# Hand-synchronised five-engine fp32 kernel for the whole window-attention block: depthwise taps split between PE and DVE, pipelined linear attention, and a batched 5x5 value convolution staged through all PSUM banks

A Trainium2 kernel in raw Bass, reviewed for correctness before it was run.

## The reference

~~~python
import numpy as np
import jax
import jax.numpy as jnp
def _softmax(x, axis=-1):
    return jax.nn.softmax(x, axis=axis)
def _gelu(x):
    return jax.nn.gelu(x, approximate=True)
def _silu(x):
    return jax.nn.silu(x)
def _sigmoid(x):
    return jax.nn.sigmoid(x)
def _layernorm(x, axis=-1, eps=1e-05):
    m = jnp.mean(x, axis=axis, keepdims=True)
    v = jnp.var(x, axis=axis, keepdims=True)
    return (x - m) / jnp.sqrt(v + eps)
def _scatter_add(tgt, idx, src, axis=0):
    return tgt.at[idx].add(src)
def _segment_sum(src, seg, n):
    return jax.ops.segment_sum(src, seg, n)
kernel_name = 'mk_conv_seq_d1_conv_nchw256_r4_8e952e'
def setup_inputs(seed: int=0):
    np.random.seed(seed)
    _w = jnp.asarray
    def _rec_inputs():
        import jax
        import jax.numpy as jnp
        _gk = jax.random.key(seed)
        x = -0.000125 + 0.9999 * jax.random.normal(jax.random.fold_in(_gk, 1), (32, 64, 16, 16), jnp.float32)
        return x
    x = _rec_inputs()
    def _L0_conv_setup():
        import jax, jax.numpy as jnp
        from jax import lax
        import numpy as np
        WR = 7
        NH = 4
        FF = 3.0
        def _conv_bn(x, w, s, b, groups=1):
            y = lax.conv_general_dilated(x, w, (1, 1), 'SAME', dimension_numbers=('NCHW', 'OIHW', 'NCHW'), feature_group_count=groups)
            return y * s[None, :, None, None] + b[None, :, None, None]
        def _ffn(x, w1, s1, b1, w2, s2, b2):
            return _conv_bn(jax.nn.relu(_conv_bn(x, w1, s1, b1)), w2, s2, b2)
        def _focus(t):
            n0 = jnp.linalg.norm(t, axis=-1, keepdims=True)
            tp = t ** FF
            return tp / jnp.linalg.norm(tp, axis=-1, keepdims=True) * n0
        def _attn(xw, wq, wkv, pos, scale_p, dwc_w, dwc_b, proj_w, proj_b):
            Bw, N, C = xw.shape
            hd = C // NH
            q = xw @ wq.T
            kv = xw @ wkv.T
            k, v = (kv[..., :C], kv[..., C:])
            k = k + pos
            sc = jax.nn.softplus(scale_p)
            q = (jax.nn.relu(q) + 1e-06) / sc
            k = (jax.nn.relu(k) + 1e-06) / sc
            q, k = (_focus(q), _focus(k))
            heads = lambda t: t.reshape(Bw, N, NH, hd).transpose(0, 2, 1, 3).reshape(Bw * NH, N, hd)
            q, k, v = (heads(q), heads(k), heads(v))
            z = 1.0 / (jnp.einsum('bic,bc->bi', q, k.sum(axis=1)) + 1e-06)
            if N * N * (hd + hd) > hd * hd * (N + N):
                kv2 = jnp.einsum('bjc,bjd->bcd', k, v)
                y = jnp.einsum('bic,bcd,bi->bid', q, kv2, z)
            else:
                qk = jnp.einsum('bic,bjc->bij', q, k)
                y = jnp.einsum('bij,bjd,bi->bid', qk, v, z)
            num = int(round(N ** 0.5))
            fm = v.reshape(-1, num, num, hd).transpose(0, 3, 1, 2)
            fm = lax.conv_general_dilated(fm, dwc_w, (1, 1), 'SAME', dimension_numbers=('NCHW', 'OIHW', 'NCHW'), feature_group_count=hd)
            fm = fm + dwc_b[None, :, None, None]
            y = y + fm.transpose(0, 2, 3, 1).reshape(-1, N, hd)
            y = y.reshape(Bw, NH, N, hd).transpose(0, 2, 1, 3).reshape(Bw, N, C)
            return y @ proj_w.T + proj_b
        def _windowed_attn(x, wq, wkv, pos, scale_p, dwc_w, dwc_b, proj_w, proj_b):
            B, C, H, W = x.shape
            xh = x.transpose(0, 2, 3, 1)
            pb, pr = (-H % WR, -W % WR)
            xh = jnp.pad(xh, ((0, 0), (0, pb), (0, pr), (0, 0)))
            pH, pW = (H + pb, W + pr)
            nH, nW = (pH // WR, pW // WR)
            xw = xh.reshape(B, nH, WR, nW, WR, C).transpose(0, 1, 3, 2, 4, 5)
            xw = xw.reshape(B * nH * nW, WR * WR, C)
            xw = _attn(xw, wq, wkv, pos, scale_p, dwc_w, dwc_b, proj_w, proj_b)
            xh = xw.reshape(B, nH, nW, WR, WR, C).transpose(0, 1, 3, 2, 4, 5).reshape(B, pH, pW, C)
            return xh[:, :H, :W].transpose(0, 3, 1, 2)
        def _forward(x, dw0_w, dw0_s, dw0_b, f0_w1, f0_s1, f0_b1, f0_w2, f0_s2, f0_b2, wq, wkv, pos, scale_p, dwc_w, dwc_b, proj_w, proj_b, dw1_w, dw1_s, dw1_b, f1_w1, f1_s1, f1_b1, f1_w2, f1_s2, f1_b2):
            C = x.shape[1]
            x = x + _conv_bn(x, dw0_w, dw0_s, dw0_b, groups=C)
            x = x + _ffn(x, f0_w1, f0_s1, f0_b1, f0_w2, f0_s2, f0_b2)
            x = x + _windowed_attn(x, wq, wkv, pos, scale_p, dwc_w, dwc_b, proj_w, proj_b)
            x = x + _conv_bn(x, dw1_w, dw1_s, dw1_b, groups=C)
            x = x + _ffn(x, f1_w1, f1_s1, f1_b1, f1_w2, f1_s2, f1_b2)
            return x
        key = jax.random.key(seed)
        ks = iter(jax.random.split(key, 32))
        rn = lambda shape, s=0.02: jax.random.normal(next(ks), shape, jnp.float32) * s
        C, H, B = (64, 16, 32)
        hid, hd = (2 * C, C // NH)
        d = {'x': jax.random.normal(next(ks), (B, C, H, H), jnp.float32)}
        d.update(dw0_w=rn((C, 1, 3, 3)), dw0_s=jnp.ones(C), dw0_b=jnp.zeros(C))
        d.update(f0_w1=rn((hid, C, 1, 1)), f0_s1=jnp.ones(hid), f0_b1=jnp.zeros(hid), f0_w2=rn((C, hid, 1, 1)), f0_s2=jnp.ones(C), f0_b2=jnp.zeros(C))
        d.update(wq=rn((C, C)), wkv=rn((2 * C, C)), pos=rn((1, WR * WR, C)), scale_p=rn((1, 1, C)), dwc_w=rn((hd, 1, 5, 5)), dwc_b=jnp.zeros(hd), proj_w=rn((C, C)), proj_b=jnp.zeros(C))
        d.update(dw1_w=rn((C, 1, 3, 3)), dw1_s=jnp.ones(C), dw1_b=jnp.zeros(C))
        d.update(f1_w1=rn((hid, C, 1, 1)), f1_s1=jnp.ones(hid), f1_b1=jnp.zeros(hid), f1_w2=rn((C, hid, 1, 1)), f1_s2=jnp.ones(C), f1_b2=jnp.zeros(C))
        return d
    _L0_conv_all = _L0_conv_setup()
    _L0_conv_in = {k: v for k, v in _L0_conv_all.items() if k in ('dw0_w', 'dw0_s', 'dw0_b', 'f0_w1', 'f0_s1', 'f0_b1', 'f0_w2', 'f0_s2', 'f0_b2', 'wq', 'wkv', 'pos', 'scale_p', 'dwc_w', 'dwc_b', 'proj_w', 'proj_b', 'dw1_w', 'dw1_s', 'dw1_b', 'f1_w1', 'f1_s1', 'f1_b1', 'f1_w2', 'f1_s2', 'f1_b2')}
    del _L0_conv_all
    return {'x': x, 'L0_conv_dw0_w': _L0_conv_in['dw0_w'], 'L0_conv_dw0_s': _L0_conv_in['dw0_s'], 'L0_conv_dw0_b': _L0_conv_in['dw0_b'], 'L0_conv_f0_w1': _L0_conv_in['f0_w1'], 'L0_conv_f0_s1': _L0_conv_in['f0_s1'], 'L0_conv_f0_b1': _L0_conv_in['f0_b1'], 'L0_conv_f0_w2': _L0_conv_in['f0_w2'], 'L0_conv_f0_s2': _L0_conv_in['f0_s2'], 'L0_conv_f0_b2': _L0_conv_in['f0_b2'], 'L0_conv_wq': _L0_conv_in['wq'], 'L0_conv_wkv': _L0_conv_in['wkv'], 'L0_conv_pos': _L0_conv_in['pos'], 'L0_conv_scale_p': _L0_conv_in['scale_p'], 'L0_conv_dwc_w': _L0_conv_in['dwc_w'], 'L0_conv_dwc_b': _L0_conv_in['dwc_b'], 'L0_conv_proj_w': _L0_conv_in['proj_w'], 'L0_conv_proj_b': _L0_conv_in['proj_b'], 'L0_conv_dw1_w': _L0_conv_in['dw1_w'], 'L0_conv_dw1_s': _L0_conv_in['dw1_s'], 'L0_conv_dw1_b': _L0_conv_in['dw1_b'], 'L0_conv_f1_w1': _L0_conv_in['f1_w1'], 'L0_conv_f1_s1': _L0_conv_in['f1_s1'], 'L0_conv_f1_b1': _L0_conv_in['f1_b1'], 'L0_conv_f1_w2': _L0_conv_in['f1_w2'], 'L0_conv_f1_s2': _L0_conv_in['f1_s2'], 'L0_conv_f1_b2': _L0_conv_in['f1_b2']}
def reference(x, L0_conv_dw0_w, L0_conv_dw0_s, L0_conv_dw0_b, L0_conv_f0_w1, L0_conv_f0_s1, L0_conv_f0_b1, L0_conv_f0_w2, L0_conv_f0_s2, L0_conv_f0_b2, L0_conv_wq, L0_conv_wkv, L0_conv_pos, L0_conv_scale_p, L0_conv_dwc_w, L0_conv_dwc_b, L0_conv_proj_w, L0_conv_proj_b, L0_conv_dw1_w, L0_conv_dw1_s, L0_conv_dw1_b, L0_conv_f1_w1, L0_conv_f1_s1, L0_conv_f1_b1, L0_conv_f1_w2, L0_conv_f1_s2, L0_conv_f1_b2):
    import jax
    import jax.numpy as jnp
    def _L0_conv_ref(x, dw0_w, dw0_s, dw0_b, f0_w1, f0_s1, f0_b1, f0_w2, f0_s2, f0_b2, wq, wkv, pos, scale_p, dwc_w, dwc_b, proj_w, proj_b, dw1_w, dw1_s, dw1_b, f1_w1, f1_s1, f1_b1, f1_w2, f1_s2, f1_b2):
        import jax, jax.numpy as jnp
        from jax import lax
        import numpy as np
        WR = 7
        NH = 4
        FF = 3.0
        def _conv_bn(x, w, s, b, groups=1):
            y = lax.conv_general_dilated(x, w, (1, 1), 'SAME', dimension_numbers=('NCHW', 'OIHW', 'NCHW'), feature_group_count=groups)
            return y * s[None, :, None, None] + b[None, :, None, None]
        def _ffn(x, w1, s1, b1, w2, s2, b2):
            return _conv_bn(jax.nn.relu(_conv_bn(x, w1, s1, b1)), w2, s2, b2)
        def _focus(t):
            n0 = jnp.linalg.norm(t, axis=-1, keepdims=True)
            tp = t ** FF
            return tp / jnp.linalg.norm(tp, axis=-1, keepdims=True) * n0
        def _attn(xw, wq, wkv, pos, scale_p, dwc_w, dwc_b, proj_w, proj_b):
            Bw, N, C = xw.shape
            hd = C // NH
            q = xw @ wq.T
            kv = xw @ wkv.T
            k, v = (kv[..., :C], kv[..., C:])
            k = k + pos
            sc = jax.nn.softplus(scale_p)
            q = (jax.nn.relu(q) + 1e-06) / sc
            k = (jax.nn.relu(k) + 1e-06) / sc
            q, k = (_focus(q), _focus(k))
            heads = lambda t: t.reshape(Bw, N, NH, hd).transpose(0, 2, 1, 3).reshape(Bw * NH, N, hd)
            q, k, v = (heads(q), heads(k), heads(v))
            z = 1.0 / (jnp.einsum('bic,bc->bi', q, k.sum(axis=1)) + 1e-06)
            if N * N * (hd + hd) > hd * hd * (N + N):
                kv2 = jnp.einsum('bjc,bjd->bcd', k, v)
                y = jnp.einsum('bic,bcd,bi->bid', q, kv2, z)
            else:
                qk = jnp.einsum('bic,bjc->bij', q, k)
                y = jnp.einsum('bij,bjd,bi->bid', qk, v, z)
            num = int(round(N ** 0.5))
            fm = v.reshape(-1, num, num, hd).transpose(0, 3, 1, 2)
            fm = lax.conv_general_dilated(fm, dwc_w, (1, 1), 'SAME', dimension_numbers=('NCHW', 'OIHW', 'NCHW'), feature_group_count=hd)
            fm = fm + dwc_b[None, :, None, None]
            y = y + fm.transpose(0, 2, 3, 1).reshape(-1, N, hd)
            y = y.reshape(Bw, NH, N, hd).transpose(0, 2, 1, 3).reshape(Bw, N, C)
            return y @ proj_w.T + proj_b
        def _windowed_attn(x, wq, wkv, pos, scale_p, dwc_w, dwc_b, proj_w, proj_b):
            B, C, H, W = x.shape
            xh = x.transpose(0, 2, 3, 1)
            pb, pr = (-H % WR, -W % WR)
            xh = jnp.pad(xh, ((0, 0), (0, pb), (0, pr), (0, 0)))
            pH, pW = (H + pb, W + pr)
            nH, nW = (pH // WR, pW // WR)
            xw = xh.reshape(B, nH, WR, nW, WR, C).transpose(0, 1, 3, 2, 4, 5)
            xw = xw.reshape(B * nH * nW, WR * WR, C)
            xw = _attn(xw, wq, wkv, pos, scale_p, dwc_w, dwc_b, proj_w, proj_b)
            xh = xw.reshape(B, nH, nW, WR, WR, C).transpose(0, 1, 3, 2, 4, 5).reshape(B, pH, pW, C)
            return xh[:, :H, :W].transpose(0, 3, 1, 2)
        def _forward(x, dw0_w, dw0_s, dw0_b, f0_w1, f0_s1, f0_b1, f0_w2, f0_s2, f0_b2, wq, wkv, pos, scale_p, dwc_w, dwc_b, proj_w, proj_b, dw1_w, dw1_s, dw1_b, f1_w1, f1_s1, f1_b1, f1_w2, f1_s2, f1_b2):
            C = x.shape[1]
            x = x + _conv_bn(x, dw0_w, dw0_s, dw0_b, groups=C)
            x = x + _ffn(x, f0_w1, f0_s1, f0_b1, f0_w2, f0_s2, f0_b2)
            x = x + _windowed_attn(x, wq, wkv, pos, scale_p, dwc_w, dwc_b, proj_w, proj_b)
            x = x + _conv_bn(x, dw1_w, dw1_s, dw1_b, groups=C)
            x = x + _ffn(x, f1_w1, f1_s1, f1_b1, f1_w2, f1_s2, f1_b2)
            return x
        return _forward(x, dw0_w, dw0_s, dw0_b, f0_w1, f0_s1, f0_b1, f0_w2, f0_s2, f0_b2, wq, wkv, pos, scale_p, dwc_w, dwc_b, proj_w, proj_b, dw1_w, dw1_s, dw1_b, f1_w1, f1_s1, f1_b1, f1_w2, f1_s2, f1_b2)
    def _gn(v, G=32, eps=1e-05):
        B_, C_, H_, W_ = v.shape
        g = v.reshape(B_, G, C_ // G, H_, W_)
        m = jnp.mean(g, axis=(2, 3, 4), keepdims=True)
        s = jnp.var(g, axis=(2, 3, 4), keepdims=True)
        return ((g - m) / jnp.sqrt(s + eps)).reshape(v.shape)
    def _ln_c(v, eps=1e-06):
        m = jnp.mean(v, axis=1, keepdims=True)
        s = jnp.var(v, axis=1, keepdims=True)
        return (v - m) / jnp.sqrt(s + eps)
    def _ln_t(v, eps=1e-05):
        m = jnp.mean(v, axis=-1, keepdims=True)
        s = jnp.var(v, axis=-1, keepdims=True)
        return (v - m) / jnp.sqrt(s + eps)
    def _to_tokens(v):
        B_, C_, H_, W_ = v.shape
        return v.reshape(B_, C_, H_ * W_).transpose(0, 2, 1)
    def _from_tokens(t, like):
        B_, C_, H_, W_ = like.shape
        return t.transpose(0, 2, 1).reshape(B_, C_, H_, W_)
    x = _L0_conv_ref(x, L0_conv_dw0_w, L0_conv_dw0_s, L0_conv_dw0_b, L0_conv_f0_w1, L0_conv_f0_s1, L0_conv_f0_b1, L0_conv_f0_w2, L0_conv_f0_s2, L0_conv_f0_b2, L0_conv_wq, L0_conv_wkv, L0_conv_pos, L0_conv_scale_p, L0_conv_dwc_w, L0_conv_dwc_b, L0_conv_proj_w, L0_conv_proj_b, L0_conv_dw1_w, L0_conv_dw1_s, L0_conv_dw1_b, L0_conv_f1_w1, L0_conv_f1_s1, L0_conv_f1_b1, L0_conv_f1_w2, L0_conv_f1_s2, L0_conv_f1_b2)
    return x
_drawn_inputs = setup_inputs
def setup_inputs(seed=0):
    import zlib
    import numpy as np
    out = dict(_drawn_inputs(seed))
    spreads = {'L0_conv_dw0_s': (1.0, 0.6),
     'L0_conv_dw0_b': (0.0, 0.1),
     'L0_conv_f0_s1': (1.0, 0.6),
     'L0_conv_f0_b1': (0.0, 0.457),
     'L0_conv_f0_s2': (1.0, 0.6),
     'L0_conv_f0_b2': (0.0, 0.1),
     'L0_conv_dwc_b': (0.0, 0.535),
     'L0_conv_proj_b': (0.0, 0.1),
     'L0_conv_dw1_s': (1.0, 0.6),
     'L0_conv_dw1_b': (0.0, 0.1),
     'L0_conv_f1_s1': (1.0, 0.6),
     'L0_conv_f1_b1': (0.0, 0.531),
     'L0_conv_f1_s2': (1.0, 0.6),
     'L0_conv_f1_b2': (0.0, 0.1)}
    factors = {'L0_conv_wq': 8.0,
     'L0_conv_wkv': 6.137,
     'L0_conv_pos': 8.0,
     'L0_conv_scale_p': 8.0,
     'L0_conv_dwc_w': 8.0,
     'L0_conv_proj_w': 3.438}
    for name, (base, spread) in spreads.items():
        noise = np.random.default_rng([zlib.crc32(name.encode()), seed]).standard_normal(out[name].shape)
        drawn = base * np.exp(spread * noise) if base else spread * noise
        out[name] = jnp.asarray(drawn.astype(out[name].dtype))
    for name, factor in factors.items():
        out[name] = (out[name] * factor).astype(out[name].dtype)
    return out
~~~

## The kernel

A first version; none has passed the check yet.

The kernel runs the whole block (depthwise conv, FFN, focused linear window attention, depthwise conv, FFN) for 32 images in one launch, with four images per group and eight groups. Activations stay in SBUF, and each group's attention overlaps the next group's convolution and FFN. Window masks, padded-token key sums and the 5x5 depthwise filter are expressed as matmuls against small constant matrices. The value convolution is done once for all groups after the attention loop, spread over all eight PSUM banks and evacuated by DVE and ACT in turn.

~~~python
from contextlib import ExitStack
import numpy as np
import concourse.bass as bass
from concourse import mybir
F32 = mybir.dt.float32
ALU = mybir.AluOpType
ACT = mybir.ActivationFunctionType
AX_X = mybir.AxisListType.X
B, C, HW, HID = 32, 64, 16, 128
NH, HD, WR = 4, 16, 7
PX = HW * HW
NG = 8
GP = 2
GC = GP * PX
TOK = WR * HW
NT = 5
TC = 2 * C
PITCH = HW + 1
PROWS = 2 * HW + 1
PADDED = 3 + (PROWS + 2) * PITCH
EPS = 1e-6
CONSTS = [("ident", 128), ("mask_band", 128), ("mask_bot", 128), ("bot_sel", 64), ("head_mask", 64),
          ("win_band", 3), ("win_bot", 6), ("pos_sel", 256), ("pad_sel", 256), ("s1", WR * 35)]
WEIGHTS = [("dw0w", 9), ("dw0s", 1), ("dw0b", 1), ("dw1w", 9), ("dw1s", 1), ("dw1b", 1),
           ("f0b1", 1), ("f0s1", 1), ("f0b2", 1), ("f0s2", 1), ("f1b1", 1), ("f1s1", 1), ("f1b2", 1), ("f1s2", 1),
           ("scale", 1), ("dwcb", 1), ("projb", 1), ("dwcw", 16), ("pos", 64),
           ("w1_0", 128), ("w1_1", 128), ("w2_0", 128), ("w2_1", 128), ("wqk", 128), ("wv", 128), ("proj", 128)]
def columns(table):
    at, out = 0, {}
    for name, n in table:
        out[name] = (at, at + n)
        at += n
    return out, at
CCOL, CTOT = columns(CONSTS)
WCOL, WTOT = columns(WEIGHTS)
def shape_constants():
    c = np.zeros((128, CTOT), np.float32)
    def put(name):
        a, b = CCOL[name]
        return c[:, a:b]
    put("ident")[:] = np.eye(128)
    tok = np.arange(128)
    band_ok = tok < TOK
    wx = np.minimum(tok % HW // WR, 2)
    n_band = tok // HW * WR + tok % HW - WR * wx
    pair, low = tok // 64, tok % 64
    bot_ok = low >= 32
    n_bot = (low // HW - 2) * WR + tok % HW - WR * wx
    same = wx[:, None] == wx[None]
    put("mask_band")[:] = same & band_ok[:, None] & band_ok[None]
    put("mask_bot")[:] = same & bot_ok[:, None] & bot_ok[None] & (pair[:, None] == pair[None])
    real = np.flatnonzero(bot_ok)
    put("bot_sel")[real, np.arange(64)] = 1
    put("head_mask")[:] = (tok[:, None] % C // HD) == (np.arange(C)[None] % NH)
    put("win_band")[:] = (wx[:, None] == np.arange(3)[None]) & band_ok[:, None]
    for j in range(2):
        put("win_bot")[:, 3 * j:3 * j + 3] = (wx[:, None] == np.arange(3)[None]) & (bot_ok & (pair == j))[:, None]
    for k, (n_of, ok) in enumerate([(n_band, band_ok), (n_bot, bot_ok)]):
        for p in np.flatnonzero(ok):
            put("pos_sel")[n_of[p], 128 * k + p] = 1
            for n in range(WR * WR):
                if (wx[p] == 2 and n % WR >= 2) or (k == 1 and n // WR >= 2):
                    put("pad_sel")[n, 128 * k + p] = 1
    s1 = put("s1").reshape(128, WR, 35)
    for dy in range(5):
        for dx in range(5):
            for y_out in range(WR):
                y_in = y_out + dy - 2
                if 0 <= y_in < WR:
                    s1[dy * 5 + dx, y_out, y_in * 5 + dx] = 1
    s2 = np.zeros((35, HW, TOK), np.float32)
    for y in range(WR):
        for dx in range(5):
            for x_out in range(HW):
                x_in = x_out + dx - 2
                if 0 <= x_in < HW and min(x_in // WR, 2) == min(x_out // WR, 2):
                    s2[y * 5 + dx, x_out, y * HW + x_in] = 1
    return c, s2.reshape(35, HW * TOK)
class Count:
    def __init__(self, sem):
        self.sem, self.n = sem, 0
    def mark(self, ins):
        ins.then_inc(self.sem, 1)
        self.n += 1
        return self.n
def window_block_kernel(nc, x, weights, consts, s2_in, out):
    PE_TAPS = [[0, 2], [0, 2, 6]]
    TAPS = [[t for t in range(9) if t not in PE_TAPS[s]] for s in range(2)]
    x_v = x.rearrange("(g j a) c h w -> g (a c) j (h w)", j=GP, a=2)
    out_v = out.rearrange("(g j a) c h w -> g (a c) j (h w)", j=GP, a=2)
    with ExitStack() as ctx:
        def sb(name, *shape):
            return ctx.enter_context(nc.sbuf_tensor(name, list(shape), F32))
        def sem(name):
            return ctx.enter_context(nc.semaphore(name))
        ps = ctx.enter_context(nc.psum_tensor("ps", [128, 8 * 512], F32))
        def bank(k, n=1):
            return ps[:, 512 * k:512 * (k + n)]
        P_DW, P_H, P_QK, P_V = 0, 1, 3, 6
        cst = sb("cst", 128, CTOT)
        wts = sb("wts", 128, WTOT)
        s2 = sb("s2", 35, HW * TOK)
        def cc(name, p=128):
            a, b = CCOL[name]
            return cst[0:p, a:b]
        def ww(name, p=128):
            a, b = WCOL[name]
            return wts[0:p, a:b]
        ident = cc("ident")
        xin = sb("xin", 128, NG, GC)
        xp = sb("xp", 128, 2, PADDED)
        acc = sb("acc", 128, 2, PROWS * HW)
        x1 = sb("x1", 128, 2, GC)
        hid = sb("hid", 128, 2, 2, GC)
        x2 = sb("x2", 128, NG, GC)
        dwf = sb("dwf", 128, 2, 9)
        diag = sb("diag", 128, 5, 128)
        w1s = sb("w1s", 128, 2, 128)
        w2s = sb("w2s", 64, 2, 128)
        w1t = sb("w1t", 128, 2, 2, 128)
        w2t = sb("w2t", 128, 2, C)
        wqks = sb("wqks", 128, 128)
        wqk = sb("wqk_bd", 128, 4, C)
        wv = sb("wv_bd", 128, 2, C)
        projt = sb("projt", 128, 2, C)
        projc = sb("projc", 128, 1)
        sp = sb("sp", 128, 12)
        inv = sb("inv", 128, 1)
        dinv = sb("dinv", 64, 64)
        ones = sb("ones", 64, 128)
        bc = sb("bc", 128, C)
        etile = sb("etile", 128, 2, C)
        pose = sb("pose", 128, NT, 2, C)
        kpad = sb("kpad", 49, 6, C)
        kpn = sb("kpn", 49, 4)
        padrhs = sb("padrhs", 49, 8, C)
        tqk = sb("tqk", 128, 2, NT, 2 * TC)
        kraw = sb("kraw", 128, NT, TC)
        sq = sb("sq", 128, NT, 2 * TC)
        t3 = sb("t3", 128, 2, NT, 2 * TC)
        s6 = sb("s6", 128, NT, 2 * TC)
        nrm = sb("nrm", 128, 4, 20)
        foc = sb("foc", 128, 2, 20)
        kf = sb("kf", 128, NT, TC)
        vband = sb("vband", 128, NG, 8, C)
        vbot = sb("vbot", 128, NG, 2, C)
        vmb = sb("vmb", 128, 3, 8, C)
        vmt = sb("vmt", 128, 6, 2, C)
        kv = sb("kv", 128, 18, C)
        prod = sb("prod", 128, NT, TC)
        den = sb("den", 128, 5, 40)
        q2 = sb("q2", 128, NT, TC)
        qt = sb("qt", 128, GP, PX)
        y = sb("y", 128, NG, GC)
        rrow = sb("rrow", 35, WR, HD)
        tband = sb("tband", TOK, HD, TOK)
        tbot = sb("tbot", 128, HD, 64)
        fmband = sb("fmband", TOK, NG * 8, C)
        fmbot = kv[0:64, 0:NG * 2, :]
        w_in, c_in, s2_arrived = sem("w_in"), sem("c_in"), sem("s2_arrived")
        x_in = [sem(f"x_in{g}") for g in range(NG)]
        zeroed = sem("zeroed")
        xp_ready, dw_ps, x1_ready = sem("xp_ready"), sem("dw_ps"), sem("x1_ready")
        h_ps, h_ready, f_ps, res_ready = sem("h_ps"), sem("h_ready"), sem("f_ps"), sem("res_ready")
        qk_ps, v_ps, tq_ready, kraw_ready, tk_ready = sem("qk_ps"), sem("v_ps"), sem("tq_ready"), sem("kraw_ready"), sem("tk_ready")
        krelu_ready = sem("krelu_ready")
        sq_ready, t3_ready, s6_ready = sem("sq_ready"), sem("t3_ready"), sem("s6_ready")
        ratio_ready, foc_ready, kf_ready = sem("ratio_ready"), sem("foc_ready"), sem("kf_ready")
        v_ready, vm_ready = sem("v_ready"), sem("vm_ready")
        kv_ps, kv_ready, ks_ps, prod_ready, q2_ready = sem("kv_ps"), sem("kv_ready"), sem("ks_ps"), sem("prod_ready"), sem("q2_ready")
        qt_ps, qt_ready, y_ps, y_ready = sem("qt_ps"), sem("qt_ready"), sem("y_ps"), sem("y_ready")
        fm_ps, fm_ready = sem("fm_ps"), sem("fm_ready")
        tp_ps, ysum_ready, pj_ps = sem("tp_ps"), sem("ysum_ready"), sem("pj_ps")
        stored = sem("stored")
        act_set, pe_set, dve_set = sem("act_set"), sem("pe_set"), sem("dve_set")
        dve_step = sem("dve_step")
        NFM = 10
        block = ctx.enter_context(nc.Block())
        def padded(m):
            v = xp[:, m % 2, 1 + PITCH:1 + PITCH + GP * (HW + 1) * PITCH]
            return v.rearrange("p (j h w) -> p j h w", j=GP, w=PITCH)[:, :, 0:HW, 0:HW]
        def tap_rows(m, tap):
            dy, dx = tap // 3 - 1, tap % 3 - 1
            at = 1 + (1 + dy) * PITCH + dx
            return xp[:, m % 2, at:at + PROWS * PITCH].rearrange("p (r w) -> p r w", w=PITCH)[:, :, 0:HW]
        def fm_chunk(c):
            if c < 8:
                src = ps[0:TOK, 512 * c:512 * c + 512].rearrange("p (d s h) -> p s d h", d=2, h=NH)
                dst = fmband[:, :, 8 * c:8 * c + 8].rearrange("p s (d h) -> p s d h", h=NH)
            else:
                src = ps[0:64, 512 * (c - 8):512 * (c - 8) + 512].rearrange("p (d s h) -> p s d h", d=8, h=NH)
                dst = fmbot[:, :, 32 * (c - 8):32 * (c - 8) + 32].rearrange("p s (d h) -> p s d h", h=NH)
            return src, dst
        def take_fm(eng, c):
            eng.wait_ge(fm_ps, c + 1)
            src, dst = fm_chunk(c)
            if c % 2:
                eng.activation(dst, src, ACT.Copy).then_inc(fm_ready, 1)
            else:
                eng.tensor_copy(dst, src).then_inc(fm_ready, 1)
        def shifted(m, tap):
            dy, dx = tap // 3 - 1, tap % 3 - 1
            at = 1 + (1 + dy) * PITCH + dx
            full = xp[:, m % 2, :]
            return bass.AP(full.tensor, full.offset + at, [list(full.ap[0]), [(HW + 1) * PITCH, GP], [PITCH, HW], [1, HW]])
        @block.sync
        def _(eng):
            eng.dma_start(wts[:, :], weights).then_inc(w_in, 16)
            for g in range(NG):
                eng.dma_start(xin[:, g, :].rearrange("p (j n) -> p j n", j=GP), x_v[g]).then_inc(x_in[g], 16)
            for g in range(NG):
                eng.wait_ge(res_ready, NG + g + 1)
                eng.dma_start(out_v[g], xin[:, g, :].rearrange("p (j n) -> p j n", j=GP)).then_inc(stored, 16)
            eng.wait_ge(stored, 16 * NG)
        @block.gpsimd
        def _(eng):
            eng.memset(xp[:, :, :], 0.0).then_inc(zeroed, 1)
            eng.memset(w1t[:, :, :, :], 0.0).then_inc(zeroed, 1)
            eng.memset(wqk[:, :, :], 0.0).then_inc(zeroed, 1)
            eng.memset(wv[:, :, :], 0.0).then_inc(zeroed, 1)
            eng.memset(projt[:, :, :], 0.0).then_inc(zeroed, 1)
            eng.memset(ones[:, :], 1.0).then_inc(zeroed, 1)
            eng.memset(tbot[:, :, :], 0.0).then_inc(zeroed, 1)
            eng.wait_ge(c_in, 16)
            eng.wait_ge(dve_set, 8)
            for g in range(NG):
                eng.wait_ge(krelu_ready, g + 1)
                if g >= 2:
                    eng.wait_ge(t3_ready, g - 1)
                    eng.wait_ge(sq_ready, g - 1)
                eng.tensor_tensor(tqk[:, g % 2, :, TC:2 * TC].rearrange("p t (a c) -> p t a c", a=2),
                                  kraw[:, :, :].rearrange("p t (a c) -> p t a c", a=2),
                                  etile[:, :, :].unsqueeze(1).broadcast_to([128, NT, 2, C]), ALU.add).then_inc(tk_ready, 1)
                eng.wait_ge(v_ready, 2 * (g + 1))
                if g >= 1:
                    eng.wait_ge(kv_ps, g)
                for w in range(3):
                    eng.tensor_scalar(vmb[:, w, :, :], vband[:, g, :, :], cc("win_band")[:, w:w + 1], 0.0,
                                      ALU.mult, ALU.add)
                for w in range(6):
                    last = eng.tensor_scalar(vmt[:, w, :, :], vbot[:, g, :, :], cc("win_bot")[:, w:w + 1], 0.0,
                                             ALU.mult, ALU.add)
                last.then_inc(vm_ready, 1)
                eng.wait_ge(sq_ready, g + 1)
                eng.wait_ge(tk_ready, g + 1)
                if g >= 2:
                    eng.wait_ge(q2_ready, g - 1)
                eng.tensor_tensor(t3[:, g % 2, :, :], sq[:, :, :], tqk[:, g % 2, :, :], ALU.mult).then_inc(t3_ready, 1)
        @block.scalar
        def _(eng):
            eng.dma_start(cst[:, :], consts).then_inc(c_in, 16)
            eng.dma_start(s2[:, :], s2_in).then_inc(s2_arrived, 16)
            eng.wait_ge(dve_set, 1)
            eng.activation(sp[:, 1:2], sp[:, 0:1], ACT.Exp, scale=-1.0).then_inc(act_set, 1)
            eng.wait_ge(dve_set, 2)
            eng.activation(sp[:, 3:4], sp[:, 2:3], ACT.Ln).then_inc(act_set, 1)
            eng.wait_ge(dve_set, 10)
            eng.activation(kpn[:, 2:3], kpn[:, 3:4], ACT.Sqrt).then_inc(act_set, 1)
            def pad(g):
                eng.wait_ge(x_in[g], 16)
                if g == 0:
                    eng.wait_ge(zeroed, 1)
                if g >= 2:
                    eng.wait_ge(x1_ready, g - 1)
                    eng.wait_ge(dw_ps, g - 1)
                eng.activation(padded(g), xin[:, g, :].rearrange("p (j h w) -> p j h w", j=GP, h=HW),
                               ACT.Copy).then_inc(xp_ready, 1)
            def hidden(m):
                s = m // NG
                for a in range(2):
                    eng.wait_ge(h_ps, 2 * m + a + 1)
                    if m >= 2 and a == 0:
                        eng.wait_ge(f_ps, m - 1)
                    eng.activation(hid[:, m % 2, a, :], bank(P_H + a), ACT.Relu,
                                   bias=ww(f"f{s}b1")).then_inc(h_ready, 1)
            def take_v(g):
                eng.wait_ge(v_ps, g + 1)
                eng.activation(vband[:, g, :, :], ps[:, 512 * P_V:512 * P_V + 512].rearrange("p (s c) -> p s c", c=C),
                               ACT.Copy).then_inc(v_ready, 1)
                eng.activation(vbot[:, g, :, :], ps[:, 512 * P_V + 512:512 * P_V + 640].rearrange("p (s c) -> p s c", c=C),
                               ACT.Copy).then_inc(v_ready, 1)
            def relu_k(g):
                eng.wait_ge(kraw_ready, g + 1)
                eng.activation(kraw[:, :, :], kraw[:, :, :], ACT.Relu).then_inc(krelu_ready, 1)
            def squares(g):
                eng.wait_ge(tq_ready, g + 1)
                eng.wait_ge(tk_ready, g + 1)
                if g >= 1:
                    eng.wait_ge(t3_ready, g)
                    eng.wait_ge(ratio_ready, g)
                eng.activation(sq[:, :, :], tqk[:, g % 2, :, :], ACT.Square).then_inc(sq_ready, 1)
            def sixth(g):
                eng.wait_ge(t3_ready, g + 1)
                eng.activation(s6[:, :, :], t3[:, g % 2, :, :], ACT.Square).then_inc(s6_ready, 1)
            def ratio(g):
                eng.wait_ge(ratio_ready, g + 1)
                eng.activation(foc[:, g % 2, :], nrm[:, 3, :], ACT.Sqrt).then_inc(foc_ready, 1)
            def take_qt(g):
                eng.wait_ge(qt_ps, g + 1)
                eng.activation(qt[:, :, :], bank(P_V).rearrange("p (j n) -> p j n", j=GP), ACT.Copy).then_inc(qt_ready, 1)
            def take_y(g):
                eng.wait_ge(y_ps, g + 1)
                eng.activation(y[:, g, :], bank(P_V + 1), ACT.Copy).then_inc(y_ready, 1)
            pad(0)
            for n in range(NG + 1):
                if n + 1 < NG:
                    pad(n + 1)
                g = n - 1
                if g >= 0:
                    take_v(g)
                    relu_k(g)
                    squares(g)
                if n < NG:
                    hidden(n)
                if g >= 0:
                    sixth(g)
                    ratio(g)
                    take_qt(g)
                    take_y(g)
            for c in range(1, NFM, 2):
                take_fm(eng, c)
            for g in range(NG):
                hidden(NG + g)
        @block.tensor
        def _(eng):
            st = Count(pe_set)
            eng.wait_ge(c_in, 16)
            eng.wait_ge(w_in, 16)
            eng.wait_ge(dve_set, 3)
            for s in range(2):
                last = eng.transpose(ps[:, 128 * s:128 * s + 128], w1s[:, s, :], ident)
            for s in range(2):
                last = eng.transpose(ps[:, 256 + 64 * s:320 + 64 * s], w2s[:, s, :], cc("ident", 64)[:, 0:64])
            st.mark(last)
            eng.transpose(ps[:, 512:576], ww("wv", 64), cc("ident", 64)[:, 0:64])
            st.mark(eng.transpose(ps[:, 576:640], ww("proj", 64), cc("ident", 64)[:, 0:64]))
            eng.wait_ge(dve_set, 4)
            st.mark(eng.matmul(ps[:, 1024:1025], projt[:, :, :].rearrange("p a c -> p (a c)"), ww("dwcb"),
                               start=True, stop=True))
            eng.wait_ge(dve_set, 5)
            eng.transpose(ps[:, 1536:1664], wqks[:, :], ident)
            eng.wait_ge(zeroed, 6)
            st.mark(eng.matmul(ps[:, 2048:2112], ones[:, :], dinv[:, :], start=True, stop=True))
            for y_out in range(WR):
                last = eng.matmul(ps[0:35, 2560 + HD * y_out:2576 + HD * y_out],
                                  cc("s1", 25)[:, 35 * y_out:35 * y_out + 35], ww("dwcw", 25), start=True, stop=True)
            st.mark(last)
            eng.wait_ge(dve_set, 6)
            for k in range(2):
                last = eng.matmul(ps[:, 3072 + 64 * k:3136 + 64 * k], cc("pos_sel", 49)[:, 128 * k:128 * k + 128],
                                  kpad[:, 0, :], start=True, stop=True)
            st.mark(last)
            eng.wait_ge(s2_arrived, 16)
            eng.wait_ge(dve_set, 7)
            for x_out in range(HW):
                o = 512 * (x_out // 4) + 112 * (x_out % 4)
                last = eng.matmul(ps[0:TOK, o:o + 112], s2[:, TOK * x_out:TOK * x_out + TOK],
                                  rrow[:, :, :].rearrange("p y d -> p (y d)"), start=True, stop=True)
            st.mark(last)
            eng.wait_ge(dve_set, 12)
            def conv(m):
                s, g = divmod(m, NG)
                eng.wait_ge(xp_ready, m + 1)
                if m >= 1:
                    eng.wait_ge(res_ready, m)
                taps = PE_TAPS[s]
                for i, tap in enumerate(taps):
                    last = eng.matmul(bank(P_DW), diag[:, 2 * s + i, :], shifted(m, tap), start=(i == 0), stop=(i == len(taps) - 1))
                last.then_inc(dw_ps, 1)
            def ffn1(m):
                s = m // NG
                eng.wait_ge(x1_ready, m + 1)
                if m >= 1:
                    eng.wait_ge(h_ready, 2 * m)
                for a in range(2):
                    eng.matmul(bank(P_H + a), w1t[:, s, a, :], x1[:, m % 2, :], start=True, stop=True).then_inc(h_ps, 1)
            def ffn2(m):
                s = m // NG
                for a in range(2):
                    eng.wait_ge(h_ready, 2 * m + a + 1)
                    last = eng.matmul(ps[64 * a:64 * a + 64, 0:512], w2t[:, s, :], hid[:, m % 2, a, :], start=True, stop=True)
                last.then_inc(f_ps, 1)
            def by_token(g, o, w, n):
                for t in range(4):
                    at = PX * (t % 2) + TOK * (t // 2)
                    eng.matmul(ps[:, o + n * t:o + n * t + n], x2[:, g, at:at + 128], w, start=True, stop=True)
                for j in range(GP):
                    at = PX * j + PX - 64
                    last = eng.matmul(ps[64 * j:64 * j + 64, o + 4 * n:o + 5 * n], x2[:, g, at:at + 64], w,
                                      start=True, stop=True)
                return last
            def project_qk(g):
                eng.wait_ge(res_ready, g + 1)
                if g >= 1:
                    eng.wait_ge(kv_ready, g)
                by_token(g, 512 * P_QK, wqk[:, :, :].rearrange("p s c -> p (s c)"), 2 * TC).then_inc(qk_ps, 1)
            def project_v(g):
                if g >= 1:
                    eng.wait_ge(y_ready, g)
                by_token(g, 512 * P_V, wv[:, :, :].rearrange("p s c -> p (s c)"), TC).then_inc(v_ps, 1)
            def key_value(g):
                eng.wait_ge(kf_ready, g + 1)
                eng.wait_ge(vm_ready, g + 1)
                for t in range(4):
                    b, j = divmod(t, 2)
                    for a in range(2):
                        o = 512 * (P_QK + j) + 192 * b
                        eng.matmul(ps[64 * a:64 * a + 64, o:o + 192], kf[:, t, 64 * a:64 * a + 64],
                                   vmb[:, :, 2 * t + a, :], start=True, stop=True)
                for a in range(2):
                    o = 512 * (P_QK + 2)
                    last = eng.matmul(ps[64 * a:64 * a + 64, o:o + 384], kf[:, 4, 64 * a:64 * a + 64],
                                      vmt[:, :, a, :], start=True, stop=True)
                last.then_inc(kv_ps, 1)
            def key_sum(g):
                eng.wait_ge(v_ready, 2 * (g + 1))
                o = 512 * P_V
                eng.matmul(ps[:, o:o + 512], cc("mask_band"), kf[:, 0:4, :].rearrange("p t c -> p (t c)"), start=True, stop=False)
                eng.matmul(ps[:, o:o + 512], cc("pad_sel", 49)[:, 0:128], padrhs[:, :, :].rearrange("p s c -> p (s c)"),
                           start=False, stop=True)
                eng.matmul(ps[:, o + 512:o + 640], cc("mask_bot"), kf[:, 4, :], start=True, stop=False)
                eng.matmul(ps[:, o + 512:o + 640], cc("pad_sel", 49)[:, 128:256],
                           padrhs[:, 0:2, :].rearrange("p s c -> p (s c)"), start=False, stop=True).then_inc(ks_ps, 1)
            def turn_q(g):
                eng.wait_ge(q2_ready, g + 1)
                v = bank(P_V).rearrange("p (j n) -> p j n", j=GP)
                for t in range(4):
                    b, j = divmod(t, 2)
                    eng.transpose(v[:, j, TOK * b:TOK * b + TOK], q2[0:TOK, t, :], cc("ident", TOK)[:, 0:TOK])
                eng.matmul(v[:, :, PX - 32:PX], q2[:, 4, :], cc("bot_sel"), start=True, stop=True).then_inc(qt_ps, 1)
            def attend(g):
                eng.wait_ge(kv_ready, g + 1)
                eng.wait_ge(qt_ready, g + 1)
                for j in range(GP):
                    for wy in range(3):
                        for wx in range(3):
                            slot = 8 * 0 + (6 * j + 3 * wy + wx if wy < 2 else 12 + 3 * j + wx)
                            ry, rx = slice(WR * wy, min(WR * wy + WR, HW)), slice(WR * wx, min(WR * wx + WR, HW))
                            for a in range(2):
                                p = slice(64 * a, 64 * a + 64)
                                src = qt[p, j, :].rearrange("p (h w) -> p h w", w=HW)[:, ry, rx]
                                dst = ps[p, 512 * (P_V + 1) + PX * j:512 * (P_V + 1) + PX * j + PX]
                                dst = dst.rearrange("p (h w) -> p h w", w=HW)[:, ry, rx]
                                last = eng.matmul(dst, kv[p, slot, :], src, start=True, stop=True)
                last.then_inc(y_ps, 1)
            for n in range(NG + 1):
                g = n - 1
                if n < NG:
                    conv(n)
                if g >= 0:
                    project_v(g)
                    project_qk(g)
                if n < NG:
                    ffn1(n)
                    ffn2(n)
                if g >= 0:
                    key_value(g)
                    key_sum(g)
                    turn_q(g)
                    attend(g)
            eng.wait_ge(y_ready, NG)
            for c in range(8):
                for d in range(2):
                    dc = 2 * c + d
                    last = eng.matmul(ps[0:TOK, 512 * c + 256 * d:512 * c + 256 * d + 256], tband[:, dc, :],
                                      vband[0:TOK, :, :, NH * dc:NH * dc + NH].rearrange("p g s h -> p (g s) h"),
                                      start=True, stop=True)
                last.then_inc(fm_ps, 1)
            for c in range(2):
                eng.wait_ge(fm_ready, c + 1 + (c == 0))
                for d in range(8):
                    dc = 8 * c + d
                    last = eng.matmul(ps[0:64, 512 * c + 64 * d:512 * c + 64 * d + 64], tbot[:, dc, :],
                                      vbot[:, :, :, NH * dc:NH * dc + NH].rearrange("p g s h -> p (g s) h"),
                                      start=True, stop=True)
                last.then_inc(fm_ps, 1)
            def turn_fm(g):
                eng.wait_ge(fm_ready, NFM)
                if g >= 2:
                    eng.wait_ge(ysum_ready, g - 1)
                v = bank(3 + g % 2).rearrange("p (j n) -> p j n", j=GP)
                for t in range(4):
                    b, j = divmod(t, 2)
                    s = 8 * g + 2 * t
                    eng.transpose(v[:, j, TOK * b:TOK * b + TOK], fmband[:, s:s + 2, :].rearrange("p s c -> p (s c)"),
                                  cc("ident", TOK)[:, 0:TOK])
                eng.transpose(v[:, :, PX - 32:PX], fmbot[:, 2 * g:2 * g + 2, :].rearrange("p s c -> p (s c)"),
                              cc("ident", 64)[:, 0:64]).then_inc(tp_ps, 1)
            def project(g):
                eng.wait_ge(ysum_ready, g + 1)
                if g >= 2:
                    eng.wait_ge(xp_ready, NG + g - 1)
                eng.matmul(bank(5 + g % 2), projt[:, :, :].rearrange("p a c -> p (a c)"), y[:, g, :],
                           start=True, stop=True).then_inc(pj_ps, 1)
            turn_fm(0)
            project(0)
            for g in range(NG):
                if g + 1 < NG:
                    turn_fm(g + 1)
                conv(NG + g)
                if g + 1 < NG:
                    project(g + 1)
                ffn1(NG + g)
                ffn2(NG + g)
        @block.vector
        def _(eng):
            st, step = Count(dve_set), Count(dve_step)
            def link(ins):
                eng.wait_ge(dve_step, step.mark(ins))
            eng.wait_ge(w_in, 16)
            link(eng.tensor_scalar(sp[:, 4:5], ww("scale"), -1.0, None, ALU.mult))
            st.mark(eng.tensor_tensor(sp[:, 0:1], ww("scale"), sp[:, 4:5], ALU.max))
            for s in range(2):
                link(eng.tensor_scalar(dwf[:, s, :], ww(f"dw{s}w"), ww(f"dw{s}s"), None, ALU.mult))
                link(eng.tensor_scalar(dwf[:, s, 4:5], dwf[:, s, 4:5], 1.0, None, ALU.add))
                eng.tensor_scalar(w1s[:, s, :], ww(f"w1_{s}"), ww(f"f{s}s1"), None, ALU.mult)
                last = eng.tensor_scalar(w2s[:, s, :], ww(f"w2_{s}", 64), ww(f"f{s}s2", 64), None, ALU.mult)
            link(last)
            eng.wait_ge(act_set, 1)
            st.mark(eng.tensor_scalar(sp[:, 2:3], sp[:, 1:2], 1.0, None, ALU.add))
            eng.wait_ge(dve_set, 2)
            st.mark(eng.tensor_scalar(sp[:, 5:6], sp[:, 2:3], 1.0, None, ALU.subtract))
            eng.wait_ge(dve_set, 3)
            link(eng.tensor_scalar(sp[:, 6:7], sp[:, 5:6], 0.0, None, ALU.is_equal))
            link(eng.tensor_tensor(sp[:, 5:6], sp[:, 5:6], sp[:, 6:7], ALU.add))
            link(eng.reciprocal(sp[:, 5:6], sp[:, 5:6]))
            link(eng.tensor_tensor(sp[:, 5:6], sp[:, 5:6], sp[:, 1:2], ALU.mult))
            eng.wait_ge(act_set, 2)
            link(eng.tensor_tensor(sp[:, 6:7], sp[:, 3:4], sp[:, 6:7], ALU.add))
            link(eng.tensor_tensor(sp[:, 6:7], sp[:, 6:7], sp[:, 5:6], ALU.mult))
            link(eng.scalar_tensor_tensor(sp[:, 7:8], ww("scale"), 0.0, sp[:, 6:7], ALU.max, ALU.add))
            link(eng.reciprocal(inv[:, :], sp[:, 7:8]))
            eng.wait_ge(pe_set, 2)
            eng.wait_ge(zeroed, 7)
            for a in range(2):
                p = slice(64 * a, 64 * a + 64)
                for s in range(2):
                    eng.tensor_copy(w1t[p, s, a, :], ps[p, 128 * s:128 * s + 128])
                eng.tensor_copy(wv[p, a, :], ps[p, 512:576])
                eng.tensor_copy(projt[p, a, :], ps[p, 576:640])
            st.mark(eng.tensor_copy(w2t[:, :, :], ps[:, 256:384].rearrange("p (s c) -> p s c", s=2)))
            eng.tensor_scalar(wqks[:, :], ww("wqk"), inv[:, 0:1], None, ALU.mult)
            st.mark(eng.tensor_scalar(dinv[:, :], cc("ident", 64)[:, 0:64], inv[0:64, 0:1], None, ALU.mult))
            eng.wait_ge(pe_set, 4)
            eng.tensor_tensor(projc[:, :], ps[:, 1024:1025], ww("projb"), ALU.add)
            for a in range(2):
                p = slice(64 * a, 64 * a + 64)
                eng.tensor_copy(wqk[p, a:a + 3:2, :], ps[p, 1536:1664].rearrange("p (s c) -> p s c", s=2))
            link(eng.tensor_copy(bc[:, :], ps[:, 2048:2112]))
            st.mark(eng.tensor_tensor(kpad[:, 0, :], ww("pos", 49), bc[0:49, :], ALU.mult))
            eng.wait_ge(pe_set, 5)
            st.mark(eng.tensor_copy(rrow[:, :, :], ps[0:35, 2560:2560 + WR * HD].rearrange("p (y d) -> p y d", d=HD)))
            for a in range(2):
                last = eng.tensor_scalar(etile[:, a, :], bc[:, :], EPS, None, ALU.mult)
            st.mark(last)
            eng.wait_ge(dve_set, 8)
            link(eng.tensor_scalar(kpad[:, 1, :], ww("pos", 49), 0.0, EPS, ALU.max, ALU.add))
            st.mark(eng.tensor_tensor(kpad[:, 2, :], kpad[:, 1, :], bc[0:49, :], ALU.mult))
            eng.wait_ge(dve_set, 9)
            link(eng.tensor_tensor(kpad[:, 3, :], kpad[:, 2, :], kpad[:, 2, :], ALU.mult))
            link(eng.tensor_reduce(kpn[:, 0:1], kpad[:, 3, :], AX_X, ALU.add))
            link(eng.tensor_tensor(kpad[:, 4, :], kpad[:, 2, :], kpad[:, 3, :], ALU.mult))
            link(eng.tensor_tensor(kpad[:, 5, :], kpad[:, 4, :], kpad[:, 4, :], ALU.mult))
            link(eng.tensor_reduce(kpn[:, 1:2], kpad[:, 5, :], AX_X, ALU.add))
            link(eng.reciprocal(kpn[:, 1:2], kpn[:, 1:2]))
            st.mark(eng.tensor_tensor(kpn[:, 3:4], kpn[:, 0:1], kpn[:, 1:2], ALU.mult))
            eng.wait_ge(act_set, 3)
            for s in range(8):
                eng.tensor_scalar(padrhs[:, s, :], kpad[:, 4, :], kpn[:, 2:3], None, ALU.mult)
            eng.wait_ge(pe_set, 6)
            for t in range(NT):
                k = t // 4
                for a in range(2):
                    last = eng.tensor_copy(pose[:, t, a, :], ps[:, 3072 + 64 * k:3136 + 64 * k])
            for s in range(2):
                for i, tap in enumerate(PE_TAPS[s]):
                    last = eng.tensor_scalar(diag[:, 2 * s + i, :], ident, dwf[:, s, tap:tap + 1], None, ALU.mult)
            eng.wait_ge(pe_set, 7)
            for q in range(4):
                src = ps[0:TOK, 512 * q:512 * q + 448].rearrange("p (x y d) -> p d y x", x=4, y=WR)
                dst = tband[:, :, :].rearrange("p d (y x) -> p d y x", x=HW)[:, :, :, 4 * q:4 * q + 4]
                last = eng.tensor_copy(dst, src)
            st.mark(last)
            eng.wait_ge(dve_set, 11)
            eng.tensor_copy(tbot[32:64, :, 0:32], tband[0:32, :, 0:32])
            st.mark(eng.tensor_copy(tbot[96:128, :, 32:64], tband[0:32, :, 0:32]))
            def tap(m, i):
                s = m // NG
                k = TAPS[s][i]
                a = acc[:, m % 2, :].rearrange("p (r w) -> p r w", w=HW)
                w = dwf[:, s, k:k + 1]
                if i == 0:
                    eng.wait_ge(xp_ready, m + 1)
                    step.mark(eng.tensor_scalar(a, tap_rows(m, k), w, ww(f"dw{s}b"), ALU.mult, ALU.add))
                else:
                    eng.wait_ge(dve_step, step.last)
                    step.mark(eng.scalar_tensor_tensor(a, tap_rows(m, k), w, a, ALU.mult, ALU.add))
                step.last = step.n
            def combine(m):
                eng.wait_ge(dw_ps, m + 1)
                eng.wait_ge(dve_step, step.last)
                if m >= 2:
                    eng.wait_ge(h_ps, 2 * (m - 1))
                full = acc[:, m % 2, :]
                a = bass.AP(full.tensor, full.offset, [list(full.ap[0]), [(HW + 1) * HW, GP], [1, PX]])
                eng.tensor_tensor(x1[:, m % 2, :].rearrange("p (j n) -> p j n", j=GP),
                                  bank(P_DW).rearrange("p (j n) -> p j n", j=GP), a, ALU.add).then_inc(x1_ready, 1)
            def residual(m):
                s, g = divmod(m, NG)
                eng.wait_ge(f_ps, m + 1)
                eng.wait_ge(x1_ready, m + 1)
                dst = x2[:, g, :] if s == 0 else xin[:, g, :]
                eng.scalar_tensor_tensor(dst, bank(P_DW), ww(f"f{s}b2"), x1[:, m % 2, :], ALU.add, ALU.add)\
                   .then_inc(res_ready, 1)
            def q_t(g):
                eng.wait_ge(qk_ps, g + 1)
                if g >= 2:
                    eng.wait_ge(t3_ready, g - 1)
                src = ps[:, 512 * P_QK:512 * P_QK + 1280].rearrange("p (t n) -> p t n", t=NT)
                e = etile[:, :, :].rearrange("p a c -> p (a c)").unsqueeze(1).broadcast_to([128, NT, TC])
                eng.scalar_tensor_tensor(tqk[:, g % 2, :, 0:TC], src[:, :, 0:TC], 0.0, e, ALU.max, ALU.add)\
                   .then_inc(tq_ready, 1)
            def k_raw(g):
                if g >= 1:
                    eng.wait_ge(tk_ready, g)
                src = ps[:, 512 * P_QK:512 * P_QK + 1280].rearrange("p (t n) -> p t n", t=NT)
                eng.tensor_tensor(kraw[:, :, :], src[:, :, TC:2 * TC], pose[:, :, :, :].rearrange("p t a c -> p t (a c)"),
                                  ALU.add).then_inc(kraw_ready, 1)
            def norm2(g):
                eng.wait_ge(sq_ready, g + 1)
                step.mark(eng.tensor_reduce(nrm[:, 0, :], sq[:, :, :].rearrange("p t (s c) -> p (t s) c", c=C), AX_X, ALU.add))
            def norm6(g):
                eng.wait_ge(s6_ready, g + 1)
                link(eng.tensor_reduce(nrm[:, 1, :], s6[:, :, :].rearrange("p t (s c) -> p (t s) c", c=C), AX_X, ALU.add))
                link(eng.reciprocal(nrm[:, 2, :], nrm[:, 1, :]))
                eng.tensor_tensor(nrm[:, 3, :], nrm[:, 0, :], nrm[:, 2, :], ALU.mult).then_inc(ratio_ready, 1)
            def ratio_of(g, qk, n):
                f = foc[:, g % 2, :].rearrange("p (t s a) -> p t s a", s=2, a=2)[:, :, qk, :]
                return f.unsqueeze(3).broadcast_to([128, NT, 2, n])
            def k_focus(g):
                eng.wait_ge(foc_ready, g + 1)
                if g >= 1:
                    eng.wait_ge(ks_ps, g)
                eng.tensor_tensor(kf[:, :, :].rearrange("p t (a c) -> p t a c", a=2),
                                  t3[:, g % 2, :, TC:2 * TC].rearrange("p t (a c) -> p t a c", a=2),
                                  ratio_of(g, 1, C), ALU.mult).then_inc(kf_ready, 1)
            def take_kv(g):
                eng.wait_ge(kv_ps, g + 1)
                if g >= 1:
                    eng.wait_ge(y_ps, g)
                src = ps[:, 512 * P_QK:512 * P_QK + 1536].rearrange("p (k n) -> p k n", k=3)[:, :, 0:384]
                mask = cc("head_mask").unsqueeze(1).unsqueeze(1).broadcast_to([128, 3, 6, C])
                eng.tensor_tensor(kv[:, :, :].rearrange("p (k s) c -> p k s c", k=3),
                                  src.rearrange("p k (s c) -> p k s c", c=C), mask, ALU.mult).then_inc(kv_ready, 1)
            def q_scale(g):
                eng.wait_ge(ks_ps, g + 1)
                o = 512 * P_V
                link(eng.tensor_tensor(prod[:, :, :], ps[:, o:o + 640].rearrange("p (t n) -> p t n", t=NT),
                                       t3[:, g % 2, :, 0:TC], ALU.mult))
                link(eng.tensor_reduce(den[:, 0, :], prod[:, :, :].rearrange("p t (s c) -> p (t s) c", c=HD), AX_X, ALU.add))
                fq = ratio_of(g, 0, NH)
                def by_head(k):
                    return den[:, k, :].rearrange("p (t a h) -> p t a h", t=NT, a=2)
                link(eng.tensor_tensor(by_head(1), by_head(0), fq, ALU.mult))
                link(eng.tensor_scalar(den[:, 2, :], den[:, 1, :], EPS, None, ALU.add))
                link(eng.reciprocal(den[:, 3, :], den[:, 2, :]))
                link(eng.tensor_tensor(by_head(4), by_head(3), fq, ALU.mult))
                if g >= 1:
                    eng.wait_ge(qt_ps, g)
                r = den[:, 4, :].rearrange("p (t s) -> p t s", t=NT).unsqueeze(3).broadcast_to([128, NT, 8, HD])
                eng.tensor_tensor(q2[:, :, :].rearrange("p t (s c) -> p t s c", c=HD),
                                  t3[:, g % 2, :, 0:TC].rearrange("p t (s c) -> p t s c", c=HD), r, ALU.mult)\
                   .then_inc(q2_ready, 1)
            nt = len(TAPS[0])
            for n in range(NG + 1):
                g = n - 1
                if n < NG:
                    tap(n, 0)
                if g >= 0:
                    q_t(g)
                    k_raw(g)
                if n < NG:
                    for i in range(1, nt):
                        tap(n, i)
                    combine(n)
                if g >= 0:
                    norm2(g)
                    norm6(g)
                if n < NG:
                    residual(n)
                if g >= 0:
                    k_focus(g)
                    take_kv(g)
                    q_scale(g)
            for c in range(0, NFM, 2):
                take_fm(eng, c)
            def add_fm(g):
                eng.wait_ge(tp_ps, g + 1)
                eng.tensor_tensor(y[:, g, :], y[:, g, :], bank(3 + g % 2), ALU.add).then_inc(ysum_ready, 1)
            def attended(g):
                m = NG + g
                eng.wait_ge(pj_ps, g + 1)
                eng.wait_ge(dw_ps, m - 1)
                eng.wait_ge(x1_ready, m - 1)
                for j in range(GP):
                    last = eng.scalar_tensor_tensor(padded(m)[:, j], bank(5 + g % 2)[:, PX * j:PX * j + PX]
                                                    .rearrange("p (h w) -> p h w", w=HW), projc[:, 0:1],
                                                    x2[:, g, PX * j:PX * j + PX].rearrange("p (h w) -> p h w", w=HW),
                                                    ALU.add, ALU.add)
                last.then_inc(xp_ready, 1)
            add_fm(0)
            attended(0)
            for g in range(NG):
                if g + 1 < NG:
                    add_fm(g + 1)
                tap(NG + g, 0)
                if g + 1 < NG:
                    attended(g + 1)
                for i in range(1, len(TAPS[1])):
                    tap(NG + g, i)
                combine(NG + g)
                if g >= 1:
                    pass
                residual(NG + g)
def kernel(**inputs):
    import concourse.bacc as bacc
    from concourse.bass_utils import run_bass_kernel_spmd
    f = {k.replace("L0_conv_", ""): np.ascontiguousarray(v) for k, v in inputs.items()}
    dt = f["x"].dtype
    consts, s2 = shape_constants()
    order = np.arange(C).reshape(NH, HD).T.ravel()
    w = np.zeros((128, WTOT), dt)
    def put(name, value, times=1):
        a, b = WCOL[name]
        value = value.reshape(value.shape[0], -1)
        for k in range(times):
            n = value.shape[0]
            w[n * k:n * k + n, a:a + value.shape[1]] = value
        return w[:, a:b]
    def put_twice(name, value):
        a, b = WCOL[name]
        n = value.shape[1]
        w[0:value.shape[0], a:a + n] = value
        w[0:value.shape[0], a + n:b] = value
    for s in range(2):
        put(f"dw{s}w", f[f"dw{s}_w"].reshape(C, 9), 2)
        put(f"dw{s}s", f[f"dw{s}_s"], 2)
        put(f"dw{s}b", f[f"dw{s}_b"], 2)
        put(f"f{s}b1", f[f"f{s}_b1"])
        put(f"f{s}s1", f[f"f{s}_s1"])
        put(f"f{s}b2", f[f"f{s}_b2"], 2)
        put(f"f{s}s2", f[f"f{s}_s2"])
        put_twice(f"w1_{s}", f[f"f{s}_w1"].reshape(HID, C))
        put(f"w2_{s}", f[f"f{s}_w2"].reshape(C, HID))
    put("scale", f["scale_p"].reshape(C), 2)
    put("dwcb", np.concatenate([f["dwc_b"][order[i] % HD:order[i] % HD + 1] for i in range(C)]), 2)
    put("projb", f["proj_b"], 2)
    put("dwcw", f["dwc_w"].reshape(HD, 25).T)
    put("pos", f["pos"].reshape(WR * WR, C))
    put_twice("wqk", np.concatenate([f["wq"], f["wkv"][:C]]))
    put_twice("wv", f["wkv"][C:][order])
    put_twice("proj", f["proj_w"][:, order])
    nc = bacc.Bacc("TRN2", target_bir_lowering=False, num_devices=1)
    arrays = {"in_x": f["x"], "in_weights": w, "in_consts": consts, "in_s2": s2}
    aps = [nc.dram_tensor(n, a.shape, mybir.dt.from_np(a.dtype), kind="ExternalInput").ap() for n, a in arrays.items()]
    out = nc.dram_tensor("out", f["x"].shape, F32, kind="ExternalOutput").ap()
    window_block_kernel(nc, *aps, out)
    r = run_bass_kernel_spmd(nc, [arrays], core_ids=[0])
    return r.results[0]["out"]
~~~

## The check

The check is the build for the chip, then a run in the instruction-level simulator with its race detector on. The run must end, and the outputs must be finite and agree with the reference within bounds. The ways it can end:

A. it passes
B. a data race: two accesses to the same memory (SBUF, PSUM or DRAM) that nothing orders, a PSUM bank conflict among them
C. a semaphore race: a wait that different increments can meet, or an increment or clear that is not ordered with a wait and can change what the wait sees
D. deadlock or hang: instructions wait on each other for ever, whether the build finds the cycle, the simulator stops, or the run times out
E. NaN or inf turns up in an output or on the way
F. wrong values: finite, but they differ from the reference by more than the check allows
G. a read of memory that was never written or still holds another tile's data, or an access out of bounds
H. the build refuses the kernel: no space, an operand or instruction that the hardware rules do not allow, or a check of the builder such as low-precision accumulation
I. the chip stops the program with an error

## The review, before the run

**Setup counters.** Every wait names the mark that produces its data. PE's s2 matmuls reuse banks 0-3 only after `dve_set` 7, when DVE has read them. PE enters the main loop after `dve_set` 12. Safe.

**Bank 0 (conv, then FFN output).** `conv(m)` waits `res_ready` m. `ffn2` follows `ffn1`, which waits `x1_ready` m+1, so `combine` has read the bank. Safe.

**Banks 1-2.** `ffn1` waits `h_ready` 2m, and `hid` reuse waits `f_ps` m-1. Safe.

**Banks 3-5.** `project_qk` waits `kv_ready` g. `key_value` waits `kf_ready` g+1, which follows `q_t` and `k_raw` on DVE. Safe.

**Banks 6-7.** These hold V, key sums, transposed q and y in turn. The chain is `v_ready`, `q2_ready`, `qt_ready`, `y_ready`. Safe.

**`project_v(7)`** runs with no `conv(8)` ahead of it and no `res_ready` wait of its own. PE has already waited `kf_ready` 7, and `k_focus(6)` follows `residual(7)` on DVE. Safe.

**Double buffers.** `tqk`, `t3`, `foc`, `x1`, `xp` and `acc` each have a wait covering the readers two trips back. For `t3` it is `q2_ready` g-1; for `xp` it is `x1_ready` and `dw_ps` g-1. `sq` is single and waits `t3_ready` g and `ratio_ready` g. Safe.

**Deadlock.** One middle trip traced on all engines closes. Stage two also closes: `attended(g+1)` needs `project(g+1)`, which needs only `conv(NG+g)` and `add_fm(g+1)`.

**`xp_ready`** is raised by ACT (1-8) and then by DVE (9-16). DVE's `tap(7, 0)` waits for 8 before its first increment, so the two are ordered. `stored` is only waited at its full total.

**`fm_ready` deserves the least trust.** `take_fm` runs on DVE for chunks 0, 2, 4, 6, 8 and on ACT for 1, 3, 5, 7, 9. Both do `.then_inc(fm_ready, 1)` on the same semaphore.

PE issues chunks 0-7 into banks 0-7 without waiting between them, so nothing orders DVE's copies against ACT's. It then reuses banks 0 and 1 under `eng.wait_ge(fm_ready, c + 1 + (c == 0))`, which is 2 for c=0 and 2 for c=1.

A value of 2 is meant to say that chunks 0 and 1 are out. It is equally met by chunks 0 and 2, both DVE, while ACT still reads bank 1. It is also met by chunks 1 and 3, both ACT, while DVE still reads bank 0. The count does not identify which bank is free.

Likely timing hides this, because PE reaches the wait after eight chunks of matmuls, so values would probably be right. A detector that asks which increments can satisfy the wait should object. The data hazard behind it is a PE write into a bank that DVE or ACT may still be reading, which the Trainium skill's PSUM page describes as a bank collision. `turn_fm`'s wait for `NFM` = 10 is the full total and is sound.

**`fmbot` over `kv`.** Writes wait `fm_ps`, which PE raises after `attend(7)`. Safe.

**Space.** The SBUF tensors sum to about 52,751 floats, or 211,004 bytes per partition. About 212,992 bytes are usable by the skill's SBUF page. It fits narrowly.

**Indices and initialisation.** `tap_rows` ends at 597 of 598. The kv slots agree between `take_kv` and `attend`. `order` matches `head_mask`. Invalid tokens get key sum 0, denominator 1e-6 and finite q, and they are dropped by slicing or multiplied by zero. All PSUM reads cover written columns.

**Numerics.** All fp32. The softplus uses a guarded log1p form. Sixth powers of eps stay near 1e-36 or above, which is normal range. Padded keys enter through `padrhs`.

**Build forms.** A few outputs have a different rank from their inputs, for example the transpose into `v[:, :, PX - 32:PX]`. A small risk.

A 6%, B 11%, C 67%, D 2%, E 1%, F 3%, G 2%, H 7%, I 1%.

Forecast: C.

## The result

The version failed with a semaphore race.

~~~text
SemaphoreRace: PE (I-1267) waits for semaphore $143 fm_ready >= 2, which can be met by DVE (I-2013) (incremented it to 1), Activation (I-454) (incremented it to 2) and also by DVE (I-2013) (incremented it to 1), DVE (I-2015) (incremented it to 3): on hardware the wait may pass after either.
~~~

## The repair

A later version passed the same check. Against the failing version:

~~~diff
--- before.py
+++ after.py
@@ -169,7 +169,7 @@
         v_ready, vm_ready = sem("v_ready"), sem("vm_ready")
         kv_ps, kv_ready, ks_ps, prod_ready, q2_ready = sem("kv_ps"), sem("kv_ready"), sem("ks_ps"), sem("prod_ready"), sem("q2_ready")
         qt_ps, qt_ready, y_ps, y_ready = sem("qt_ps"), sem("qt_ready"), sem("y_ps"), sem("y_ready")
-        fm_ps, fm_ready = sem("fm_ps"), sem("fm_ready")
+        fm_ps, fm_act, fm_dve = sem("fm_ps"), sem("fm_act"), sem("fm_dve")
         tp_ps, ysum_ready, pj_ps = sem("tp_ps"), sem("ysum_ready"), sem("pj_ps")
         stored = sem("stored")
         act_set, pe_set, dve_set = sem("act_set"), sem("pe_set"), sem("dve_set")
@@ -195,9 +195,9 @@
             eng.wait_ge(fm_ps, c + 1)
             src, dst = fm_chunk(c)
             if c % 2:
-                eng.activation(dst, src, ACT.Copy).then_inc(fm_ready, 1)
+                eng.activation(dst, src, ACT.Copy).then_inc(fm_act, 1)
             else:
-                eng.tensor_copy(dst, src).then_inc(fm_ready, 1)
+                eng.tensor_copy(dst, src).then_inc(fm_dve, 1)
         def shifted(m, tap):
             dy, dx = tap // 3 - 1, tap % 3 - 1
             at = 1 + (1 + dy) * PITCH + dx
@@ -467,7 +467,7 @@
                                       start=True, stop=True)
                 last.then_inc(fm_ps, 1)
             for c in range(2):
-                eng.wait_ge(fm_ready, c + 1 + (c == 0))
+                eng.wait_ge((fm_dve, fm_act)[c], 1)
                 for d in range(8):
                     dc = 8 * c + d
                     last = eng.matmul(ps[0:64, 512 * c + 64 * d:512 * c + 64 * d + 64], tbot[:, dc, :],
@@ -475,7 +475,8 @@
                                       start=True, stop=True)
                 last.then_inc(fm_ps, 1)
             def turn_fm(g):
-                eng.wait_ge(fm_ready, NFM)
+                eng.wait_ge(fm_dve, NFM // 2)
+                eng.wait_ge(fm_act, NFM // 2)
                 if g >= 2:
                     eng.wait_ge(ysum_ready, g - 1)
                 v = bank(3 + g % 2).rearrange("p (j n) -> p j n", j=GP)
~~~

## Why

**The fault.** The copies that empty the value-convolution chunks are shared by two engines. DVE runs `for c in range(0, NFM, 2):` and takes chunks 0, 2, 4, 6, 8. ACT runs `for c in range(1, NFM, 2):` and takes chunks 1, 3, 5, 7, 9. In `take_fm` both branches end in `.then_inc(fm_ready, 1)`, so one semaphore counts completions from two engines that nothing orders against each other.

PE fills banks 0 to 7 with chunks 0 to 7 without waiting between them. It then reuses bank 0 for chunk 8 and bank 1 for chunk 9. The guard is `eng.wait_ge(fm_ready, c + 1 + (c == 0))`, which is 0 + 1 + 1 = 2 for c = 0 and 1 + 1 + 0 = 2 for c = 1. To be right, the first wait must imply that chunk 0 is out of bank 0, and the second that chunk 1 is out of bank 1.

A value of 2 implies neither:

- Chunks 0 and 1 give 2, and both banks are free.
- Chunks 0 and 2, both DVE, give 2 while ACT may still be reading bank 1.
- Chunks 1 and 3, both ACT, give 2 while DVE may still be reading bank 0.

Each copy waits only `eng.wait_ge(fm_ps, c + 1)`, so either engine can run ahead of the other.

**The message.** It names `fm_ready >= 2` with three increments: DVE to 1, ACT to 2, DVE to 3. Each engine goes through its own chunks in order. DVE's two increments are therefore chunks 0 and 2, and ACT's one is chunk 1. In the simulated order chunks 0 and 1 met the wait. The alternative set, chunks 0 and 2, meets it equally, and that is the second case in the list above. That set leaves bank 0 free but not bank 1, so it endangers the c = 1 trip; for the c = 0 trip the harmful set is the third case.

**The repair.** Replacing `fm_ready` by `fm_act` and `fm_dve`, with each `take_fm` branch raising its own, is the first half of the cure. The second half is `eng.wait_ge((fm_dve, fm_act)[c], 1)`. DVE's first increment of `fm_dve` can only be chunk 0, and ACT's first of `fm_act` can only be chunk 1. Each wait now names the one copy that frees the bank about to be written. That supplies the missing order itself, so it is a cure and does not merely silence the check.

The two waits in `turn_fm`, for `NFM // 2` = 5 on each semaphore, follow from the split. The old wait for `NFM` = 10 was the full total and could be met only by all ten copies. Nothing else changed in the diff.

A smaller change also follows from the counts: in place of the two waits for 2, wait once for `fm_ready` 8 before the loop `for c in range(2):`. Until chunk 8 is issued, only chunks 0 to 7 can raise the semaphore, so 8 has a single meaning. It would make PE wait for all eight copies. Not run.

**Not settled.** The message does not name the trip of the reported wait, and both trips wait for 2; the instruction ids, if they follow program order, fit the c = 0 trip. No output of the failing version is shown, so whether its values would have been right is unknown.

## On a chip

It could do harm on a chip if one copying engine fell behind the other: PE could write chunk 8 or 9 into a bank still being read, on partitions 0 to 63, which the readers also cover. By the Trainium skill's page "PSUM — Partial Sum Buffer", two engines on one bank and quadrant at the same time raise a collision error and the reader mostly gets wrong data; the chunk could also be overwritten before it is copied out. No chip run is shown, and the run shown does not establish that the timing ever gets there.

## The review in hindsight

The review was right in cause and letter. The deciding step was listing which engine raises `fm_ready` for which chunk and then asking which pairs reach 2: "It is equally met by chunks 0 and 2, both DVE, while ACT still reads bank 1." That is the alternative set in the tool's message. It also separated this wait from the one for `NFM`, which is a full total.

Its remark that timing likely hides the fault and that "values would probably be right" rests on no run. The order in the message, chunk 0, then 1, then 2, is consistent with it but does not prove it.

Apart from the `NFM` wait, which was split along with its semaphore, the places it closed as safe, among them SBUF space, the other PSUM banks and the hand-over of `xp_ready` from ACT to DVE, are unchanged in the version that passed.

## What to carry to other kernels

For compute engines such as DVE and ACT whose increments nothing orders against each other, give each engine its own semaphore, so that in-order completion makes the n-th increment mean one definite piece, or wait for the full total of everything that can have been raised by then. The first of these does not carry over to a DMA queue, whose transfers need not complete in order.
